# A change to a kernel

A Trainium2 kernel in Tile for eight cores. Each change is traced through the code before it is run; then its result is given, and at the end why.

## The inputs

From the reference program:

~~~python
kernel_name = 'mk_seq_preln_d1_jaxref_r4_3f6865'
~~~

The reference program's inputs, by name, type and shape, before any split over the cores:

~~~text
L0_attn_x: bfloat16 [8, 1024, 256]
L0_attn_Wq: bfloat16 [256, 256]
L0_attn_bq: bfloat16 [256]
L0_attn_Wk: bfloat16 [256, 256]
L0_attn_bk: bfloat16 [256]
L0_attn_Wv: bfloat16 [256, 256]
L0_attn_bv: bfloat16 [256]
L0_attn_Wo: bfloat16 [256, 256]
L0_attn_bo: bfloat16 [256]
L0_attn_dp_w1: bfloat16 [256, 128]
L0_attn_dp_b1: bfloat16 [128]
L0_attn_ln_g: bfloat16 [128]
L0_attn_ln_b: bfloat16 [128]
L0_attn_dp_w2: bfloat16 [128, 1]
L0_attn_dp_b2: bfloat16 [1]
L0_attn_g_w1: bfloat16 [1, 16]
L0_attn_g_b1: bfloat16 [16]
L0_attn_g_w2: bfloat16 [16, 1]
L0_attn_g_b2: bfloat16 [1]
L0_ffn_gate_w: bfloat16 [8, 256]
L0_ffn_gate_bias: bfloat16 [8]
L0_ffn_w1: bfloat16 [8, 128, 256]
L0_ffn_w2: bfloat16 [8, 256, 128]
L0_ffn_w3: bfloat16 [8, 128, 256]
L0_ffn_shared_gate_w: bfloat16 [256, 256]
L0_ffn_shared_up_w: bfloat16 [256, 256]
L0_ffn_shared_down_w: bfloat16 [256, 256]
~~~

## The kernel

This version passes the check below.

~~~python
import concourse.bass as bass
import concourse.tile as tile
from concourse import mybir
from concourse.kernels.custom_comms.mesh import tile_mesh_allgather_device
from concourse.masks import make_identity
BF = mybir.dt.bfloat16
HF = mybir.dt.float16
F32 = mybir.dt.float32
ACTF = mybir.ActivationFunctionType
ALU = mybir.AluOpType
AX = mybir.AxisListType
S = 1024
E = 256
NB = 8
H = 16
EPS = 1e-5
SHIFT = 24.0
GROUPS = [list(range(8))]
def input_shard_spec():
    w = ("core_a", "core_b", "hbm")
    return {
        "L0_attn_x": (w, None, None),
        "L0_ffn_w1": (w, None, None),
        "L0_ffn_w2": (w, None, None),
        "L0_ffn_w3": (w, None, None),
        "L0_ffn_shared_gate_w": (w, None),
        "L0_ffn_shared_up_w": (w, None),
        "L0_ffn_shared_down_w": (w, None),
    }
CHUNKS = [(0, 2), (2, 2), (4, 2), (6, 1), (7, 1)]
LAG = 2
def kernel(tc, ins, outs):
    nc = tc.nc
    out = outs[0]
    a = {k[len("L0_attn_"):]: v[:] for k, v in ins.items() if k.startswith("L0_attn_")}
    f = {k[len("L0_ffn_"):]: v[:] for k, v in ins.items() if k.startswith("L0_ffn_")}
    V, G, A, T = nc.vector, nc.gpsimd, nc.scalar, nc.tensor
    with (
        tc.sbuf_pool(name="const", bufs=1) as cp,
        tc.sbuf_pool(name="big", bufs=1) as bp,
        tc.sbuf_pool(name="work", bufs=2) as wp,
        tc.sbuf_pool(name="pp", bufs=16) as ppool,
        tc.tile_pool(name="dr", bufs=2, space=bass.MemoryType.DRAM) as drp,
        tc.psum_pool(name="ps_s", bufs=2) as ps_s,
        tc.psum_pool(name="ps_o", bufs=1) as ps_o,
        tc.psum_pool(name="ps_f", bufs=2) as ps_f,
        tc.psum_pool(name="ps_a", bufs=1) as ps_a,
    ):
        def pf(shape, dt=F32):
            return ps_f.tile(shape, dt, name="pf", tag="pf")
        def pa(shape, dt=F32):
            return ps_a.tile(shape, dt, name="pa", tag="pa")
        x_sb = bp.tile([128, NB, E], BF, name="x_sb")
        xr = a["x"][0].rearrange("(b p) e -> p b e", p=128)
        def load(eng, name, shape, src):
            t = cp.tile(shape, BF, name=name)
            eng.dma_start(out=t[:], in_=src)
            return t
        def bcast(eng, name, n, src):
            t = cp.tile([128, n], BF, name=name)
            eng.dma_start(out=t[:], in_=src.partition_broadcast(128))
            return t
        SY, AC = nc.sync, nc.scalar
        SY.dma_start(out=x_sb[:, 0:2, :], in_=xr[:, 0:2, :])
        wk = load(AC, "wk", [128, 2, E], a["Wk"].rearrange("(k p) d -> p k d", p=128))
        wq = load(SY, "wq", [128, 2, E], a["Wq"].rearrange("(k p) d -> p k d", p=128))
        AC.dma_start(out=x_sb[:, 2:8, :], in_=xr[:, 2:8, :])
        bk = load(SY, "bk", [128, 2], a["bk"].rearrange("(c p) -> p c", p=128))
        bq = load(SY, "bq", [128, 2], a["bq"].rearrange("(c p) -> p c", p=128))
        wvh = cp.tile([128, 2, 384], BF, name="wvh")
        AC.dma_start(out=wvh[:, :, 256:384], in_=a["dp_w1"].rearrange("(k p) d -> p k d", p=128))
        SY.dma_start(out=wvh[:, :, 0:256], in_=a["Wv"].rearrange("(k p) d -> p k d", p=128))
        bvh = cp.tile([128, 384], BF, name="bvh")
        SY.dma_start(out=bvh[:, 256:384], in_=a["dp_b1"].partition_broadcast(128))
        SY.dma_start(out=bvh[:, 0:256], in_=a["bv"].partition_broadcast(128))
        w1n = load(SY, "w1n", [128, E], f["w1"][0])
        w3n = load(SY, "w3n", [128, E], f["w3"][0])
        w2n = load(SY, "w2n", [128, 2, 128], f["w2"][0].rearrange("(j p) f -> p j f", p=128))
        shn = cp.tile([96, E], BF, name="shn")
        for i, n_ in enumerate(("shared_gate_w", "shared_up_w", "shared_down_w")):
            SY.dma_start(out=shn[32 * i:32 * i + 32, :], in_=f[n_])
        lng = bcast(SY, "lng", 128, a["ln_g"])
        lnb = bcast(SY, "lnb", 128, a["ln_b"])
        dpw2 = bcast(SY, "dpw2", 128, a["dp_w2"].rearrange("h o -> (h o)"))
        dpb2 = bcast(SY, "dpb2", 1, a["dp_b2"])
        gw1 = bcast(SY, "gw1", 16, a["g_w1"].rearrange("o h -> (o h)"))
        gb1 = bcast(SY, "gb1", 16, a["g_b1"])
        gw2 = bcast(SY, "gw2", 16, a["g_w2"].rearrange("h o -> (h o)"))
        gb2 = bcast(SY, "gb2", 1, a["g_b2"])
        bo = bcast(SY, "bo", E, a["bo"])
        wo = load(SY, "wo", [128, 2, E], a["Wo"].rearrange("(k p) d -> p k d", p=128))
        gbias = bcast(SY, "gbias", 8, f["gate_bias"])
        gwn = load(SY, "gwn", [8, E], f["gate_w"])
        mhalf = cp.tile([128, 8], F32, name="mhalf")
        G.memset(mhalf[:], -0.5)
        ident = cp.tile([128, 128], BF, name="ident")
        make_identity(nc, ident[:])
        identh = cp.tile([128, 128], HF, name="identh")
        G.tensor_copy(identh[:], ident[:])
        nshift = cp.tile([128, 1], F32, name="nshift")
        G.memset(nshift[:], -SHIFT)
        hm = cp.tile([128, 8, 256], HF, name="hm")
        G.memset(hm[:], 1.0)
        G.affine_select(out=hm[:], in_=hm[:], pattern=[[-16, 8], [0, 256]], compare_op=ALU.is_ge, fill=0.0, base=0, channel_multiplier=1)
        G.affine_select(out=hm[:], in_=hm[:], pattern=[[16, 8], [0, 256]], compare_op=ALU.is_ge, fill=0.0, base=15, channel_multiplier=-1)
        low8 = cp.tile([128, 8, 8], F32, name="low8")
        up8 = cp.tile([128, 8, 8], F32, name="up8")
        for t_, sgn_ in ((low8, 1), (up8, -1)):
            G.memset(t_[:], 1.0)
            G.affine_select(out=t_[:], in_=t_[:], pattern=[[sgn_, 8], [-sgn_, 8]], compare_op=ALU.is_gt, fill=0.0, base=0, channel_multiplier=0)
        bqf = cp.tile([128, 2], F32, name="bqf")
        bkf = cp.tile([128, 2], F32, name="bkf")
        gb2f = cp.tile([128, 1], F32, name="gb2f")
        def rstd_of(var, n, name):
            r = wp.tile([128, n], F32, name=name)
            ve = wp.tile([128, n], F32, name=name + "e")
            V.tensor_scalar(ve[:], var, EPS, None, ALU.add)
            G.tensor_tensor(r[:], ve[:], mhalf[:, 0:n], ALU.pow)
            return r
        xnT = bp.tile([128, 2, S], HF, name="xnT")
        kT = bp.tile([128, 2, S], HF, name="kT")
        qm = [bp.tile([128, 8, S], HF, name=f"qm{c}") for c in range(2)]
        def unit(u, on_act):
            t0 = u * 256
            mv = wp.tile([128, 2, 2], F32, name="mv")
            for bi in range(2):
                st = wp.tile([128, 6], F32, name="st", bufs=4)
                V.bn_stats(out=st[:], in_=x_sb[:, 2 * u + bi, :])
                V.bn_aggr(out=mv[:, bi, :], in_=st[:])
            rs = rstd_of(mv[:, :, 1], 2, "rs")
            xn = wp.tile([128, 2, E], HF, name="xn")
            for bi in range(2):
                V.tensor_scalar(xn[:, bi, :], x_sb[:, 2 * u + bi, :], mv[:, bi, 0:1], rs[:, bi:bi + 1], ALU.subtract, ALU.mult)
            pt = pf([128, 2, 256], HF)
            for j in range(2):
                for bi in range(2):
                    T.transpose(pt[:, j, bi * 128:(bi + 1) * 128], xn[:, bi, j * 128:(j + 1) * 128], identh[:])
            if on_act:
                A.copy(xnT[:, :, t0:t0 + 256], pt[:])
            else:
                V.tensor_copy(xnT[:, :, t0:t0 + 256], pt[:])
            for w, bias, is_k in ((wk, bkf, True), (wq, bqf, False)):
                p = pf([128, 2, 256], F32)
                for c in range(2):
                    for k in range(2):
                        T.matmul(p[:, c, :], w[:, k, c * 128:(c + 1) * 128], xnT[:, k, t0:t0 + 256], start=(k == 0), stop=(k == 1))
                q = None if is_k else wp.tile([128, 2, 256], HF, name="q")
                for c in range(2):
                    dst = kT[:, c, t0:t0 + 256] if is_k else q[:, c, :]
                    if on_act and is_k:
                        A.activation(dst, p[:, c, :], ACTF.Identity, bias=bias[:, c:c + 1])
                    else:
                        V.tensor_scalar(dst, p[:, c, :], bias[:, c:c + 1], None, ALU.add)
                if not is_k:
                    for c in range(2):
                        V.tensor_tensor(qm[c][:, :, t0:t0 + 256], q[:, c, None, :].to_broadcast([128, 8, 256]), hm[:], ALU.mult)
        vp = bp.tile([128, NB, H, 17], HF, name="vp")
        gate = bp.tile([128, NB], F32, name="gate")
        vtmp = bp.tile([128, NB, 256], HF, name="vtmp")
        hn = bp.tile([128, NB, 128], HF, name="hn")
        hbs = bp.tile([128, NB, 128], F32, name="hbs")
        mvh = bp.tile([128, NB, 2], F32, name="mvh")
        def vh_block(b):
            p = pf([128, 384], F32)
            for k in range(2):
                T.matmul(p[:], xnT[:, k, b * 128:(b + 1) * 128], wvh[:, k, :], start=(k == 0), stop=(k == 1))
            hb = hbs[:, b, :]
            V.tensor_tensor(hb, p[:, 256:384], bvh[:, 256:384], ALU.add)
            V.tensor_tensor(vtmp[:, b, :], p[:, 0:256], bvh[:, 0:256], ALU.add)
            st = wp.tile([128, 6], F32, name="sth", bufs=4)
            V.bn_stats(out=st[:], in_=hb)
            V.bn_aggr(out=mvh[:, b, :], in_=st[:])
        def gate_path():
            r = rstd_of(mvh[:, :, 1], 8, "rh")
            for b in range(NB):
                V.tensor_scalar(hn[:, b, :], hbs[:, b, :], mvh[:, b, 0:1], r[:, b:b + 1], ALU.subtract, ALU.mult)
            hg = wp.tile([128, NB, 128], HF, name="hg", bufs=1)
            V.tensor_tensor(hg[:], hn[:], lng[:, None, :].to_broadcast([128, NB, 128]), ALU.mult)
            V.tensor_tensor(hg[:], hg[:], lnb[:, None, :].to_broadcast([128, NB, 128]), ALU.add)
            hgel = wp.tile([128, NB, 128], HF, name="hgel", bufs=1)
            A.activation(hgel[:], hg[:], ACTF.Gelu)
            V.tensor_tensor(hgel[:], hgel[:], dpw2[:, None, :].to_broadcast([128, NB, 128]), ALU.mult)
            dr = wp.tile([128, NB], F32, name="dr", bufs=1)
            V.tensor_reduce(dr[:], hgel[:], AX.X, ALU.add)
            V.tensor_scalar(dr[:], dr[:], dpb2[:, 0:1], None, ALU.add)
            g1 = wp.tile([128, NB, 16], F32, name="g1", bufs=1)
            V.tensor_tensor(g1[:], dr[:, :, None].to_broadcast([128, NB, 16]), gw1[:, None, :].to_broadcast([128, NB, 16]), ALU.mult)
            V.tensor_tensor(g1[:], g1[:], gb1[:, None, :].to_broadcast([128, NB, 16]), ALU.add)
            g2 = wp.tile([128, NB, 16], F32, name="g2", bufs=1)
            A.activation(g2[:], g1[:], ACTF.Gelu)
            V.tensor_tensor(g2[:], g2[:], gw2[:, None, :].to_broadcast([128, NB, 16]), ALU.mult)
            g3 = wp.tile([128, NB], F32, name="g3", bufs=1)
            V.tensor_reduce(g3[:], g2[:], AX.X, ALU.add)
            A.activation(gate[:], g3[:], ACTF.Tanh, bias=gb2f[:])
            for b in range(NB):
                V.tensor_scalar(vp[:, b, :, 0:16], vtmp[:, b, :].rearrange("p (h d) -> p h d", d=16), gate[:, b:b + 1], None, ALU.mult)
        wmine = bp.tile([128, 960], BF, name="wmine")
        wall = bp.tile([128, 8, 960], BF, name="wall")
        gwT = bp.tile([128, 2, 8], BF, name="gwT")
        wsh = bp.tile([128, 2, 2, 256], BF, name="wsh")
        def weight_prep():
            p = pa([128, 960], BF)
            for i, s_ in enumerate([w1n[:, 0:128], w1n[:, 128:256], w3n[:, 0:128], w3n[:, 128:256], w2n[:, 0, :], w2n[:, 1, :]]):
                T.transpose(p[:, i * 128:(i + 1) * 128], s_, ident[:])
            for j in range(2):
                T.transpose(p[:, 768 + j * 96:768 + (j + 1) * 96], shn[:, j * 128:(j + 1) * 128], ident[0:96, 0:96])
            V.tensor_copy(wmine[:], p[:])
            tile_mesh_allgather_device(tc, wall[:], wmine[:], "R p f -> S p R f", replica_groups=GROUPS)
            for j in range(2):
                for i in range(2):
                    o = 768 + j * 96 + i * 32
                    G.tensor_copy(wsh[:, i, j, :].rearrange("p (r f) -> p r f", f=32), wall[:, :, o:o + 32])
            p2 = pa([128, 2, 8], BF)
            for j in range(2):
                T.transpose(p2[:, j, :], gwn[:, j * 128:(j + 1) * 128], ident[0:8, 0:8])
            V.tensor_copy(gwT[:], p2[:])
        def up_w(e, which, j):
            if e < 8:
                o = which * 256 + j * 128
                return wall[:, e, o:o + 128]
            k = e - 8
            return wsh[:, which, j, k * 128:(k + 1) * 128]
        def down_w(e):
            if e < 8:
                return wall[:, e, 512:768]
            o = 768 + (e - 8) * 96 + 64
            return wall[:, :, o:o + 32]
        x2 = bp.tile([128, NB, E], F32, name="x2")
        oT = bp.tile([128, 2, S], HF, name="oT")
        fin = bp.tile([128, NB, E], BF, name="fin")
        def tiles_of(ci):
            qb0, nqb = CHUNKS[ci]
            for c in range(2):
                for kb in range(qb0 + nqb):
                    skip = max(0, kb - qb0)
                    w = (nqb - skip) * 128
                    per = 1024 // w
                    for h0 in range(0, 8, per):
                        yield (ci, c, kb, skip, w, list(range(h0, h0 + per)))
        def qk_exp(t):
            ci, c, kb, skip, w, hs = t
            qb0, nqb = CHUNKS[ci]
            qs = (qb0 + skip) * 128
            n = len(hs)
            s = ps_s.tile([128, n, w], F32, name="s", tag="s")
            per = 512 // w
            for h0 in range(0, n, per):
                T.matmul(s[:, h0:h0 + per, :], kT[:, c, kb * 128:(kb + 1) * 128],
                         qm[c][:, hs[h0]:hs[h0] + per, qs:qs + w], start=True, stop=True)
            p = ppool.tile([128, n, w], BF, name="p", tag="p")
            A.activation(p[:], s[:], ACTF.Exp, bias=nshift[:], scale=0.25)
            if kb >= qb0:
                G.affine_select(out=p[:, :, 0:128], in_=p[:, :, 0:128], pattern=[[0, n], [1, 128]],
                                compare_op=ALU.is_ge, fill=0.0, base=0, channel_multiplier=-1)
            return p
        obs = {}
        def pv(t, p):
            ci, c, kb, skip, w, hs = t
            qb0, nqb = CHUNKS[ci]
            first = (ci, c) not in obs
            if first:
                obs[(ci, c)] = ps_o.tile([128, nqb, 8, 17], F32, name="ob", tag="ob")
            ob = obs[(ci, c)]
            for hi, h in enumerate(hs):
                for qi in range(nqb - skip):
                    qb = qi + skip
                    T.matmul(ob[:, qb, h, :], p[:, hi, qi * 128:(qi + 1) * 128], vp[:, kb, c * 8 + h, :],
                             start=first, stop=(kb == qb0 + qb), skip_group_check=True)
                    first = False
            if kb == qb0 + nqb - 1 and hs[-1] == 7:
                rc = wp.tile([128, nqb, 8], F32, name="rc")
                V.reciprocal(rc[:], ob[:, :, :, 16])
                on = wp.tile([128, nqb, 8, 16], HF, name="on")
                V.tensor_tensor(on[:], ob[:, :, :, 0:16], rc[:, :, :, None].to_broadcast([128, nqb, 8, 16]), ALU.mult)
                pt = pa([128, nqb * 128], HF)
                for qb in range(nqb):
                    T.transpose(pt[:, qb * 128:(qb + 1) * 128], on[:, qb].rearrange("p h d -> p (h d)"), identh[:])
                V.tensor_copy(oT[:, c, qb0 * 128:(qb0 + nqb) * 128], pt[:])
                return c == 1
            return False
        def post(ci):
            qb0, nqb = CHUNKS[ci]
            n = nqb * 128
            mv = wp.tile([128, nqb, 2], F32, name="mv2")
            for qb in range(nqb):
                b = qb0 + qb
                p = pa([128, E], F32)
                for c in range(2):
                    T.matmul(p[:], oT[:, c, b * 128:(b + 1) * 128], wo[:, c, :], start=(c == 0), stop=(c == 1))
                V.tensor_tensor(x2[:, b, :], p[:], x2[:, b, :], ALU.add)
                st = wp.tile([128, 6], F32, name="st2", bufs=4)
                V.bn_stats(out=st[:], in_=x2[:, b, :])
                V.bn_aggr(out=mv[:, qb, :], in_=st[:])
                yield
            rs = rstd_of(mv[:, :, 1], nqb, "rs2")
            yn = wp.tile([128, nqb, E], HF, name="yn")
            for qb in range(nqb):
                V.tensor_scalar(yn[:, qb, :], x2[:, qb0 + qb, :], mv[:, qb, 0:1], rs[:, qb:qb + 1], ALU.subtract, ALU.mult)
            pt = pa([128, 2, n], HF)
            for j in range(2):
                for qb in range(nqb):
                    T.transpose(pt[:, j, qb * 128:(qb + 1) * 128], yn[:, qb, j * 128:(j + 1) * 128], identh[:])
            yT = wp.tile([128, 2, n], HF, name="yT")
            V.tensor_copy(yT[:], pt[:])
            yield
            pl = pa([128, nqb, 8], F32)
            for qb in range(nqb):
                for j in range(2):
                    T.matmul(pl[:, qb, :], yT[:, j, qb * 128:(qb + 1) * 128], gwT[:, j, :], start=(j == 0), stop=(j == 1))
            sg = wp.tile([128, nqb, 8], F32, name="sg")
            A.activation(sg[:], pl[:], ACTF.Tanh, scale=0.5)
            V.tensor_scalar(sg[:], sg[:], 0.5, 0.5, ALU.mult, ALU.add)
            sc = wp.tile([128, nqb, 8], F32, name="sc")
            V.tensor_tensor(sc[:], sg[:], gbias[:, None, :].to_broadcast([128, nqb, 8]), ALU.add)
            sc4 = sc[:].rearrange("p b (g k) -> p b g k", k=2)
            gs = wp.tile([128, nqb, 4], F32, name="gs")
            V.tensor_tensor(gs[:], sc4[:, :, :, 0], sc4[:, :, :, 1], ALU.add)
            def rank(v, m, nm):
                d = wp.tile([128, nqb, m, m], F32, name=nm + "d")
                V.tensor_tensor(d[:], v[:, :, None, :].to_broadcast([128, nqb, m, m]), v[:, :, :, None].to_broadcast([128, nqb, m, m]), ALU.subtract)
                l = wp.tile([128, nqb, m, m], F32, name=nm + "l")
                u_ = wp.tile([128, nqb, m, m], F32, name=nm + "u")
                for qb in range(nqb):
                    V.scalar_tensor_tensor(l[:, qb], d[:, qb], 0.0, low8[:, 0:m, 0:m], ALU.is_ge, ALU.mult)
                    V.scalar_tensor_tensor(u_[:, qb], d[:, qb], 0.0, up8[:, 0:m, 0:m], ALU.is_gt, ALU.mult)
                V.tensor_tensor(l[:], l[:], u_[:], ALU.add)
                r = wp.tile([128, nqb, m], F32, name=nm + "r")
                V.tensor_reduce(r[:], l[:], AX.X, ALU.add)
                return r
            gr = rank(gs[:], 4, "gr")
            yield
            tmp = wp.tile([128, nqb, 4, 2], F32, name="tmpv")
            V.scalar_tensor_tensor(tmp[:], gr[:, :, :, None].to_broadcast([128, nqb, 4, 2]), 1.5, sc4, ALU.is_lt, ALU.mult)
            er = rank(tmp[:].rearrange("p b g k -> p b (g k)"), 8, "er")
            yield
            ws = wp.tile([128, nqb, 8], F32, name="ws")
            V.scalar_tensor_tensor(ws[:], er[:], 1.5, sg[:], ALU.is_lt, ALU.mult)
            den = wp.tile([128, nqb], F32, name="den")
            V.tensor_reduce(den[:], ws[:], AX.X, ALU.add)
            V.tensor_scalar(den[:], den[:], 1e-20, None, ALU.add)
            V.reciprocal(den[:], den[:])
            ew = wp.tile([128, nqb, 8], HF, name="ew")
            V.scalar_tensor_tensor(ew[:], ws[:], 1.25, den[:, :, None].to_broadcast([128, nqb, 8]), ALU.mult, ALU.mult)
            pe = pa([8, n], HF)
            for qb in range(nqb):
                T.transpose(pe[:, qb * 128:(qb + 1) * 128], ew[:, qb, :], identh[:])
            ewT = wp.tile([8, n], HF, name="ewT")
            V.tensor_copy(ewT[:], pe[:])
            ewd = drp.tile([8, n], HF, name="ewd")
            SY.dma_start(out=ewd[:], in_=ewT[:])
            ewb = wp.tile([128, 8, n], HF, name="ewb")
            SY.dma_start(out=ewb[:], in_=ewd[:].rearrange("e t -> (e t)").partition_broadcast(128).rearrange("p (e t) -> p e t", e=8))
            yield
            g = 256 // n
            u = wp.tile([128, 10, n], BF, name="u")
            for e0 in [8, 9][::g] + list(range(0, 8, g)):
                pp_ = pf([128, 2, g, n], F32)
                for ee in range(g):
                    for which in range(2):
                        for j in range(2):
                            T.matmul(pp_[:, which, ee, :], up_w(e0 + ee, which, j), yT[:, j, :], start=(j == 0), stop=(j == 1))
                th = wp.tile([128, g, n], HF, name="th", bufs=3)
                A.activation(th[:], pp_[:, 0], ACTF.Tanh, scale=0.5)
                v1 = wp.tile([128, g, n], F32, name="v1", bufs=3)
                if e0 >= 8:
                    V.scalar_tensor_tensor(v1[:], th[:], 1.0, pp_[:, 0], ALU.add, ALU.mult)
                    V.scalar_tensor_tensor(u[:, e0:e0 + g, :], v1[:], 0.5, pp_[:, 1], ALU.mult, ALU.mult)
                else:
                    V.scalar_tensor_tensor(v1[:], th[:], 1.0, pp_[:, 0], ALU.add, ALU.mult)
                    v2 = wp.tile([128, g, n], F32, name="v2", bufs=3)
                    V.tensor_tensor(v2[:], v1[:], pp_[:, 1], ALU.mult)
                    G.tensor_tensor(u[:, e0:e0 + g, :], v2[:], ewb[:, e0:e0 + g, :], ALU.mult)
                yield
            py = pf([128, nqb, E], F32)
            for qb in range(nqb):
                for k in range(10):
                    T.matmul(py[:, qb, :], u[:, k, qb * 128:(qb + 1) * 128], down_w(k), start=(k == 0), stop=(k == 9))
            V.tensor_tensor(fin[:, qb0:qb0 + nqb, :], py[:], x2[:, qb0:qb0 + nqb, :], ALU.add)
            yield
            every = wp.tile([128, 8, nqb * E], BF, name="every", bufs=2)
            mine = fin[:, qb0:qb0 + nqb, :].rearrange("p b e -> p (b e)")
            tile_mesh_allgather_device(tc, every[:], mine, "R p f -> S p R f", replica_groups=GROUPS)
            for qb in range(nqb):
                t0 = (qb0 + qb) * 128
                SY.dma_start(out=out[:, t0:t0 + 128, :].rearrange("r p e -> p r e"),
                             in_=every[:, :, qb * E:(qb + 1) * E])
            yield
        V.tensor_copy(bkf[:], bk[:])
        V.tensor_copy(bqf[:], bq[:])
        unit(0, True)
        G.memset(vp[:, :, :, 16:17], 1.0)
        aux = []
        pend = []
        def pull(k):
            while k > 0 and aux:
                try:
                    next(aux[0])
                    k -= 1
                except StopIteration:
                    aux.pop(0)
        def flush(limit):
            while len(pend) > limit:
                t, p = pend.pop(0)
                if pv(t, p):
                    aux.append(post(t[0]))
        for ci in range(len(CHUNKS)):
            for t in tiles_of(ci):
                p = qk_exp(t)
                pend.append((t, p))
                if ci > 0:
                    flush(LAG)
                    pull(2)
            if ci == 0:
                for u_ in range(1, 4):
                    unit(u_, False)
                for b in range(NB):
                    vh_block(b)
                V.tensor_copy(gb2f[:], gb2[:])
                gate_path()
                weight_prep()
                for b in range(NB):
                    G.tensor_tensor(x2[:, b, :], x_sb[:, b, :], bo[:], ALU.add)
        flush(0)
        pull(10 ** 6)
~~~

## The check

Each version is built for the chip and then run in the instruction-level simulator with its race detector on. The run must end, and the outputs must be finite and agree with the reference within bounds. A version can fail by a data race, a semaphore race, a deadlock, NaN or inf, wrong values, a read of memory that it has not written, or a refusal by the build. The simulator fills memory that was never written with NaN and refuses most reads of bytes that still belong to an earlier tile. Tile gives a tile its slot at its first write; tiles of one tag take their slots in the order in which the code first writes them, while other ready work may be reordered; a deadlock over slots is found when the kernel is built. The race detector takes semaphore waits and drains, with what follows from them, as order. Queue order serves between TensorE's matmuls and transposes, except in the row-tile case below; on another engine it does not order a compute instruction's write after an earlier compute instruction's read, whatever the distance. It also counts as data races, when nothing orders them, two engines on one PSUM bank and 32-partition quadrant, reads included; two matmuls from different row tiles of one tiling mode into one bank and quadrant; and two Pool instructions in which different Q7 cores both read or both write the same 16 partitions, the cores being counted from each operand's start partition. A wait on an engine's compute instruction covers its earlier compute instructions. Most reads of SBUF or PSUM bytes last written under another tensor's name are refused, padding included.

## Change 1, to the kernel above

~~~diff
--- before.py
+++ after.py
@@ -39,7 +39,7 @@
         tc.sbuf_pool(name="const", bufs=1) as cp,
         tc.sbuf_pool(name="big", bufs=1) as bp,
         tc.sbuf_pool(name="work", bufs=2) as wp,
-        tc.sbuf_pool(name="pp", bufs=16) as ppool,
+        tc.sbuf_pool(name="pp", bufs=24) as ppool,
         tc.tile_pool(name="dr", bufs=2, space=bass.MemoryType.DRAM) as drp,
         tc.psum_pool(name="ps_s", bufs=2) as ps_s,
         tc.psum_pool(name="ps_o", bufs=1) as ps_o,
@@ -63,32 +63,33 @@
         SY, AC = nc.sync, nc.scalar
         SY.dma_start(out=x_sb[:, 0:2, :], in_=xr[:, 0:2, :])
         wk = load(AC, "wk", [128, 2, E], a["Wk"].rearrange("(k p) d -> p k d", p=128))
+        bk = load(SY, "bk", [128, 2], a["bk"].rearrange("(c p) -> p c", p=128))
         wq = load(SY, "wq", [128, 2, E], a["Wq"].rearrange("(k p) d -> p k d", p=128))
         AC.dma_start(out=x_sb[:, 2:8, :], in_=xr[:, 2:8, :])
-        bk = load(SY, "bk", [128, 2], a["bk"].rearrange("(c p) -> p c", p=128))
         bq = load(SY, "bq", [128, 2], a["bq"].rearrange("(c p) -> p c", p=128))
         wvh = cp.tile([128, 2, 384], BF, name="wvh")
         AC.dma_start(out=wvh[:, :, 256:384], in_=a["dp_w1"].rearrange("(k p) d -> p k d", p=128))
         SY.dma_start(out=wvh[:, :, 0:256], in_=a["Wv"].rearrange("(k p) d -> p k d", p=128))
         bvh = cp.tile([128, 384], BF, name="bvh")
-        SY.dma_start(out=bvh[:, 256:384], in_=a["dp_b1"].partition_broadcast(128))
+        AC.dma_start(out=bvh[:, 256:384], in_=a["dp_b1"].partition_broadcast(128))
         SY.dma_start(out=bvh[:, 0:256], in_=a["bv"].partition_broadcast(128))
+        gv = cp.tile([128, 3], BF, name="gv")
+        SY.dma_start(out=gv[:, 0:1], in_=a["ln_g"].rearrange("(p o) -> p o", o=1))
+        SY.dma_start(out=gv[:, 1:2], in_=a["ln_b"].rearrange("(p o) -> p o", o=1))
+        SY.dma_start(out=gv[:, 2:3], in_=a["dp_w2"])
+        dpb2 = bcast(SY, "dpb2", 1, a["dp_b2"])
+        gw1 = bcast(SY, "gw1", 16, a["g_w1"].rearrange("o h -> (o h)"))
+        gb1 = bcast(SY, "gb1", 16, a["g_b1"])
+        gw2 = bcast(SY, "gw2", 16, a["g_w2"].rearrange("h o -> (h o)"))
+        gb2 = bcast(SY, "gb2", 1, a["g_b2"])
+        wo = load(SY, "wo", [128, 2, E], a["Wo"].rearrange("(k p) d -> p k d", p=128))
+        bo = bcast(SY, "bo", E, a["bo"])
         w1n = load(SY, "w1n", [128, E], f["w1"][0])
         w3n = load(SY, "w3n", [128, E], f["w3"][0])
         w2n = load(SY, "w2n", [128, 2, 128], f["w2"][0].rearrange("(j p) f -> p j f", p=128))
         shn = cp.tile([96, E], BF, name="shn")
         for i, n_ in enumerate(("shared_gate_w", "shared_up_w", "shared_down_w")):
             SY.dma_start(out=shn[32 * i:32 * i + 32, :], in_=f[n_])
-        lng = bcast(SY, "lng", 128, a["ln_g"])
-        lnb = bcast(SY, "lnb", 128, a["ln_b"])
-        dpw2 = bcast(SY, "dpw2", 128, a["dp_w2"].rearrange("h o -> (h o)"))
-        dpb2 = bcast(SY, "dpb2", 1, a["dp_b2"])
-        gw1 = bcast(SY, "gw1", 16, a["g_w1"].rearrange("o h -> (o h)"))
-        gb1 = bcast(SY, "gb1", 16, a["g_b1"])
-        gw2 = bcast(SY, "gw2", 16, a["g_w2"].rearrange("h o -> (h o)"))
-        gb2 = bcast(SY, "gb2", 1, a["g_b2"])
-        bo = bcast(SY, "bo", E, a["bo"])
-        wo = load(SY, "wo", [128, 2, E], a["Wo"].rearrange("(k p) d -> p k d", p=128))
         gbias = bcast(SY, "gbias", 8, f["gate_bias"])
         gwn = load(SY, "gwn", [8, E], f["gate_w"])
         mhalf = cp.tile([128, 8], F32, name="mhalf")
@@ -99,18 +100,14 @@
         G.tensor_copy(identh[:], ident[:])
         nshift = cp.tile([128, 1], F32, name="nshift")
         G.memset(nshift[:], -SHIFT)
+        hm8 = cp.tile([128, 8], HF, name="hm8")
+        G.memset(hm8[:], 1.0)
+        G.affine_select(out=hm8[:], in_=hm8[:], pattern=[[-16, 8]], compare_op=ALU.is_ge, fill=0.0, base=0, channel_multiplier=1)
+        G.affine_select(out=hm8[:], in_=hm8[:], pattern=[[16, 8]], compare_op=ALU.is_ge, fill=0.0, base=15, channel_multiplier=-1)
         hm = cp.tile([128, 8, 256], HF, name="hm")
-        G.memset(hm[:], 1.0)
-        G.affine_select(out=hm[:], in_=hm[:], pattern=[[-16, 8], [0, 256]], compare_op=ALU.is_ge, fill=0.0, base=0, channel_multiplier=1)
-        G.affine_select(out=hm[:], in_=hm[:], pattern=[[16, 8], [0, 256]], compare_op=ALU.is_ge, fill=0.0, base=15, channel_multiplier=-1)
-        low8 = cp.tile([128, 8, 8], F32, name="low8")
-        up8 = cp.tile([128, 8, 8], F32, name="up8")
-        for t_, sgn_ in ((low8, 1), (up8, -1)):
-            G.memset(t_[:], 1.0)
-            G.affine_select(out=t_[:], in_=t_[:], pattern=[[sgn_, 8], [-sgn_, 8]], compare_op=ALU.is_gt, fill=0.0, base=0, channel_multiplier=0)
-        bqf = cp.tile([128, 2], F32, name="bqf")
+        V.tensor_copy(hm[:], hm8[:, :, None].to_broadcast([128, 8, 256]))
         bkf = cp.tile([128, 2], F32, name="bkf")
-        gb2f = cp.tile([128, 1], F32, name="gb2f")
+        gvf = cp.tile([128, 2], F32, name="gvf")
         def rstd_of(var, n, name):
             r = wp.tile([128, n], F32, name=name)
             ve = wp.tile([128, n], F32, name=name + "e")
@@ -120,69 +117,72 @@
         xnT = bp.tile([128, 2, S], HF, name="xnT")
         kT = bp.tile([128, 2, S], HF, name="kT")
         qm = [bp.tile([128, 8, S], HF, name=f"qm{c}") for c in range(2)]
-        def unit(u, on_act):
+        def ln_units(u0, nu, on_act):
+            nb = 2 * nu
+            mv = wp.tile([128, nb, 2], F32, name=f"mv{nu}", bufs=1)
+            for bi in range(nb):
+                st = wp.tile([128, 6], F32, name="st", bufs=4)
+                V.bn_stats(out=st[:], in_=x_sb[:, 2 * u0 + bi, :])
+                V.bn_aggr(out=mv[:, bi, :], in_=st[:])
+            rs = rstd_of(mv[:, :, 1], nb, f"rs{nu}")
+            for u in range(nu):
+                t0 = (u0 + u) * 256
+                xn = wp.tile([128, 2, E], HF, name="xn")
+                for bi in range(2):
+                    i = 2 * u + bi
+                    V.tensor_scalar(xn[:, bi, :], x_sb[:, 2 * u0 + i, :], mv[:, i, 0:1], rs[:, i:i + 1], ALU.subtract, ALU.mult)
+                pt = pf([128, 2, 256], HF)
+                for j in range(2):
+                    for bi in range(2):
+                        T.transpose(pt[:, j, bi * 128:(bi + 1) * 128], xn[:, bi, j * 128:(j + 1) * 128], identh[:])
+                if on_act:
+                    A.copy(xnT[:, :, t0:t0 + 256], pt[:])
+                else:
+                    V.tensor_copy(xnT[:, :, t0:t0 + 256], pt[:])
+        def qk_unit(u, on_act):
             t0 = u * 256
-            mv = wp.tile([128, 2, 2], F32, name="mv")
-            for bi in range(2):
-                st = wp.tile([128, 6], F32, name="st", bufs=4)
-                V.bn_stats(out=st[:], in_=x_sb[:, 2 * u + bi, :])
-                V.bn_aggr(out=mv[:, bi, :], in_=st[:])
-            rs = rstd_of(mv[:, :, 1], 2, "rs")
-            xn = wp.tile([128, 2, E], HF, name="xn")
-            for bi in range(2):
-                V.tensor_scalar(xn[:, bi, :], x_sb[:, 2 * u + bi, :], mv[:, bi, 0:1], rs[:, bi:bi + 1], ALU.subtract, ALU.mult)
-            pt = pf([128, 2, 256], HF)
-            for j in range(2):
-                for bi in range(2):
-                    T.transpose(pt[:, j, bi * 128:(bi + 1) * 128], xn[:, bi, j * 128:(j + 1) * 128], identh[:])
-            if on_act:
-                A.copy(xnT[:, :, t0:t0 + 256], pt[:])
-            else:
-                V.tensor_copy(xnT[:, :, t0:t0 + 256], pt[:])
-            for w, bias, is_k in ((wk, bkf, True), (wq, bqf, False)):
+            for w, bias, is_k in ((wk, bk, True), (wq, bq, False)):
                 p = pf([128, 2, 256], F32)
                 for c in range(2):
                     for k in range(2):
                         T.matmul(p[:, c, :], w[:, k, c * 128:(c + 1) * 128], xnT[:, k, t0:t0 + 256], start=(k == 0), stop=(k == 1))
-                q = None if is_k else wp.tile([128, 2, 256], HF, name="q")
-                for c in range(2):
-                    dst = kT[:, c, t0:t0 + 256] if is_k else q[:, c, :]
-                    if on_act and is_k:
-                        A.activation(dst, p[:, c, :], ACTF.Identity, bias=bias[:, c:c + 1])
-                    else:
-                        V.tensor_scalar(dst, p[:, c, :], bias[:, c:c + 1], None, ALU.add)
-                if not is_k:
+                if is_k and on_act:
+                    for c in range(2):
+                        A.activation(kT[:, c, t0:t0 + 256], p[:, c, :], ACTF.Identity, bias=bkf[:, c:c + 1])
+                elif is_k:
+                    V.tensor_tensor(kT[:, :, t0:t0 + 256], p[:], bias[:, :, None].to_broadcast([128, 2, 256]), ALU.add)
+                else:
+                    q = wp.tile([128, 2, 256], HF, name="q")
+                    V.tensor_tensor(q[:], p[:], bias[:, :, None].to_broadcast([128, 2, 256]), ALU.add)
                     for c in range(2):
                         V.tensor_tensor(qm[c][:, :, t0:t0 + 256], q[:, c, None, :].to_broadcast([128, 8, 256]), hm[:], ALU.mult)
         vp = bp.tile([128, NB, H, 17], HF, name="vp")
         gate = bp.tile([128, NB], F32, name="gate")
-        vtmp = bp.tile([128, NB, 256], HF, name="vtmp")
-        hn = bp.tile([128, NB, 128], HF, name="hn")
-        hbs = bp.tile([128, NB, 128], F32, name="hbs")
+        hv = bp.tile([128, NB, 384], HF, name="hv")
         mvh = bp.tile([128, NB, 2], F32, name="mvh")
         def vh_block(b):
             p = pf([128, 384], F32)
             for k in range(2):
                 T.matmul(p[:], xnT[:, k, b * 128:(b + 1) * 128], wvh[:, k, :], start=(k == 0), stop=(k == 1))
-            hb = hbs[:, b, :]
-            V.tensor_tensor(hb, p[:, 256:384], bvh[:, 256:384], ALU.add)
-            V.tensor_tensor(vtmp[:, b, :], p[:, 0:256], bvh[:, 0:256], ALU.add)
+            V.tensor_tensor(hv[:, b, :], p[:], bvh[:], ALU.add)
             st = wp.tile([128, 6], F32, name="sth", bufs=4)
-            V.bn_stats(out=st[:], in_=hb)
+            V.bn_stats(out=st[:], in_=hv[:, b, 256:384])
             V.bn_aggr(out=mvh[:, b, :], in_=st[:])
         def gate_path():
+            V.tensor_copy(gvf[:], gv[:, 0:2])
             r = rstd_of(mvh[:, :, 1], 8, "rh")
+            pt = pa([128, NB, 128], HF)
             for b in range(NB):
-                V.tensor_scalar(hn[:, b, :], hbs[:, b, :], mvh[:, b, 0:1], r[:, b:b + 1], ALU.subtract, ALU.mult)
+                hn = wp.tile([128, 128], HF, name="hn", bufs=3)
+                V.tensor_scalar(hn[:], hv[:, b, 256:384], mvh[:, b, 0:1], r[:, b:b + 1], ALU.subtract, ALU.mult)
+                T.transpose(pt[:, b, :], hn[:], identh[:])
             hg = wp.tile([128, NB, 128], HF, name="hg", bufs=1)
-            V.tensor_tensor(hg[:], hn[:], lng[:, None, :].to_broadcast([128, NB, 128]), ALU.mult)
-            V.tensor_tensor(hg[:], hg[:], lnb[:, None, :].to_broadcast([128, NB, 128]), ALU.add)
-            hgel = wp.tile([128, NB, 128], HF, name="hgel", bufs=1)
-            A.activation(hgel[:], hg[:], ACTF.Gelu)
-            V.tensor_tensor(hgel[:], hgel[:], dpw2[:, None, :].to_broadcast([128, NB, 128]), ALU.mult)
+            A.activation(hg[:], pt[:], ACTF.Gelu, scale=gvf[:, 0:1], bias=gvf[:, 1:2])
+            pd = pf([128, NB], F32)
+            for b in range(NB):
+                T.matmul(pd[:, b:b + 1], hg[:, b, :], gv[:, 2:3], start=True, stop=True)
             dr = wp.tile([128, NB], F32, name="dr", bufs=1)
-            V.tensor_reduce(dr[:], hgel[:], AX.X, ALU.add)
-            V.tensor_scalar(dr[:], dr[:], dpb2[:, 0:1], None, ALU.add)
+            V.tensor_scalar(dr[:], pd[:], dpb2[:, 0:1], None, ALU.add)
             g1 = wp.tile([128, NB, 16], F32, name="g1", bufs=1)
             V.tensor_tensor(g1[:], dr[:, :, None].to_broadcast([128, NB, 16]), gw1[:, None, :].to_broadcast([128, NB, 16]), ALU.mult)
             V.tensor_tensor(g1[:], g1[:], gb1[:, None, :].to_broadcast([128, NB, 16]), ALU.add)
@@ -191,12 +191,23 @@
             V.tensor_tensor(g2[:], g2[:], gw2[:, None, :].to_broadcast([128, NB, 16]), ALU.mult)
             g3 = wp.tile([128, NB], F32, name="g3", bufs=1)
             V.tensor_reduce(g3[:], g2[:], AX.X, ALU.add)
-            A.activation(gate[:], g3[:], ACTF.Tanh, bias=gb2f[:])
-            for b in range(NB):
-                V.tensor_scalar(vp[:, b, :, 0:16], vtmp[:, b, :].rearrange("p (h d) -> p h d", d=16), gate[:, b:b + 1], None, ALU.mult)
+            V.tensor_scalar(g3[:], g3[:], gb2[:, 0:1], None, ALU.add)
+            A.activation(gate[:], g3[:], ACTF.Tanh)
+            for b in range(4):
+                V.tensor_scalar(vp[:, b, :, 0:16], hv[:, b, 0:256].rearrange("p (h d) -> p h d", d=16), gate[:, b:b + 1], None, ALU.mult)
+            for b in range(4, 8):
+                G.tensor_tensor(vp[:, b, :, 0:16], hv[:, b, 0:256].rearrange("p (h d) -> p h d", d=16),
+                                gate[:, b:b + 1, None].to_broadcast([128, 16, 16]), ALU.mult)
         wmine = bp.tile([128, 960], BF, name="wmine")
         wall = bp.tile([128, 8, 960], BF, name="wall")
         gwT = bp.tile([128, 2, 8], BF, name="gwT")
+        thr8 = cp.tile([128, 8, 8], F32, name="thr8")
+        sel = cp.tile([8, 8, 128], HF, name="sel")
+        def late_consts():
+            G.memset(thr8[:], 0.0)
+            G.affine_select(out=thr8[:], in_=thr8[:], pattern=[[-1, 8], [1, 8]], compare_op=ALU.is_ge, fill=-1e-37, base=0, channel_multiplier=0)
+            G.memset(sel[:], 1.0)
+            G.affine_select(out=sel[:], in_=sel[:], pattern=[[-1, 8], [0, 128]], compare_op=ALU.is_equal, fill=0.0, base=0, channel_multiplier=1)
         wsh = bp.tile([128, 2, 2, 256], BF, name="wsh")
         def weight_prep():
             p = pa([128, 960], BF)
@@ -281,6 +292,7 @@
         def post(ci):
             qb0, nqb = CHUNKS[ci]
             n = nqb * 128
+            tail = ci == len(CHUNKS) - 1
             mv = wp.tile([128, nqb, 2], F32, name="mv2")
             for qb in range(nqb):
                 b = qb0 + qb
@@ -318,14 +330,9 @@
             def rank(v, m, nm):
                 d = wp.tile([128, nqb, m, m], F32, name=nm + "d")
                 V.tensor_tensor(d[:], v[:, :, None, :].to_broadcast([128, nqb, m, m]), v[:, :, :, None].to_broadcast([128, nqb, m, m]), ALU.subtract)
-                l = wp.tile([128, nqb, m, m], F32, name=nm + "l")
-                u_ = wp.tile([128, nqb, m, m], F32, name=nm + "u")
-                for qb in range(nqb):
-                    V.scalar_tensor_tensor(l[:, qb], d[:, qb], 0.0, low8[:, 0:m, 0:m], ALU.is_ge, ALU.mult)
-                    V.scalar_tensor_tensor(u_[:, qb], d[:, qb], 0.0, up8[:, 0:m, 0:m], ALU.is_gt, ALU.mult)
-                V.tensor_tensor(l[:], l[:], u_[:], ALU.add)
+                V.tensor_tensor(d[:], d[:], thr8[:, None, 0:m, 0:m].to_broadcast([128, nqb, m, m]), ALU.is_gt)
                 r = wp.tile([128, nqb, m], F32, name=nm + "r")
-                V.tensor_reduce(r[:], l[:], AX.X, ALU.add)
+                V.tensor_reduce(r[:], d[:], AX.X, ALU.add)
                 return r
             gr = rank(gs[:], 4, "gr")
             yield
@@ -346,38 +353,51 @@
                 T.transpose(pe[:, qb * 128:(qb + 1) * 128], ew[:, qb, :], identh[:])
             ewT = wp.tile([8, n], HF, name="ewT")
             V.tensor_copy(ewT[:], pe[:])
-            ewd = drp.tile([8, n], HF, name="ewd")
-            SY.dma_start(out=ewd[:], in_=ewT[:])
-            ewb = wp.tile([128, 8, n], HF, name="ewb")
-            SY.dma_start(out=ewb[:], in_=ewd[:].rearrange("e t -> (e t)").partition_broadcast(128).rearrange("p (e t) -> p e t", e=8))
-            yield
-            g = 256 // n
+            if not tail:
+                ewd = drp.tile([8, n], HF, name="ewd")
+                SY.dma_start(out=ewd[:], in_=ewT[:])
+                ewb = wp.tile([128, 8, n], HF, name="ewb")
+                SY.dma_start(out=ewb[:], in_=ewd[:].rearrange("e t -> (e t)").partition_broadcast(128).rearrange("p (e t) -> p e t", e=8))
+            yield
             u = wp.tile([128, 10, n], BF, name="u")
-            for e0 in [8, 9][::g] + list(range(0, 8, g)):
-                pp_ = pf([128, 2, g, n], F32)
+            if tail:
+                groups = [(8, 2), (0, 4), (4, 4)]
+            else:
+                g = 256 // n
+                groups = [(e0, g) for e0 in [8, 9][::g] + list(range(0, 8, g))]
+            for e0, g in groups:
+                if tail:
+                    pp_ = ps_s.tile([128, 2, g, n], F32, name="s", tag="s")
+                else:
+                    pp_ = pf([128, 2, g, n], F32)
                 for ee in range(g):
                     for which in range(2):
                         for j in range(2):
                             T.matmul(pp_[:, which, ee, :], up_w(e0 + ee, which, j), yT[:, j, :], start=(j == 0), stop=(j == 1))
-                th = wp.tile([128, g, n], HF, name="th", bufs=3)
+                th = wp.tile([128, g, n], HF, name="th%d" % g, bufs=3)
                 A.activation(th[:], pp_[:, 0], ACTF.Tanh, scale=0.5)
-                v1 = wp.tile([128, g, n], F32, name="v1", bufs=3)
+                v1 = wp.tile([128, g, n], F32, name="v1%d" % g, bufs=3)
+                V.scalar_tensor_tensor(v1[:], th[:], 1.0, pp_[:, 0], ALU.add, ALU.mult)
                 if e0 >= 8:
-                    V.scalar_tensor_tensor(v1[:], th[:], 1.0, pp_[:, 0], ALU.add, ALU.mult)
                     V.scalar_tensor_tensor(u[:, e0:e0 + g, :], v1[:], 0.5, pp_[:, 1], ALU.mult, ALU.mult)
                 else:
-                    V.scalar_tensor_tensor(v1[:], th[:], 1.0, pp_[:, 0], ALU.add, ALU.mult)
-                    v2 = wp.tile([128, g, n], F32, name="v2", bufs=3)
+                    v2 = wp.tile([128, g, n], F32, name="v2%d" % g, bufs=3)
                     V.tensor_tensor(v2[:], v1[:], pp_[:, 1], ALU.mult)
-                    G.tensor_tensor(u[:, e0:e0 + g, :], v2[:], ewb[:, e0:e0 + g, :], ALU.mult)
+                    if tail:
+                        eb = pf([128, g, n], F32)
+                        for ee in range(g):
+                            T.matmul(eb[:, ee, :], sel[:, e0 + ee, :], ewT[:], start=True, stop=True)
+                        V.tensor_tensor(u[:, e0:e0 + g, :], v2[:], eb[:], ALU.mult)
+                    else:
+                        G.tensor_tensor(u[:, e0:e0 + g, :], v2[:], ewb[:, e0:e0 + g, :], ALU.mult)
                 yield
-            py = pf([128, nqb, E], F32)
-            for qb in range(nqb):
-                for k in range(10):
-                    T.matmul(py[:, qb, :], u[:, k, qb * 128:(qb + 1) * 128], down_w(k), start=(k == 0), stop=(k == 9))
+            py = pa([128, nqb, E], F32) if tail else pf([128, nqb, E], F32)
+            for qb in range(nqb):
+                for k in [8, 9] + list(range(8)):
+                    T.matmul(py[:, qb, :], u[:, k, qb * 128:(qb + 1) * 128], down_w(k), start=(k == 8), stop=(k == 7))
             V.tensor_tensor(fin[:, qb0:qb0 + nqb, :], py[:], x2[:, qb0:qb0 + nqb, :], ALU.add)
             yield
-            every = wp.tile([128, 8, nqb * E], BF, name="every", bufs=2)
+            every = wp.tile([128, 8, nqb * E], BF, name="every", bufs=3)
             mine = fin[:, qb0:qb0 + nqb, :].rearrange("p b e -> p (b e)")
             tile_mesh_allgather_device(tc, every[:], mine, "R p f -> S p R f", replica_groups=GROUPS)
             for qb in range(nqb):
@@ -386,8 +406,8 @@
                              in_=every[:, :, qb * E:(qb + 1) * E])
             yield
         V.tensor_copy(bkf[:], bk[:])
-        V.tensor_copy(bqf[:], bq[:])
-        unit(0, True)
+        ln_units(0, 1, True)
+        qk_unit(0, True)
         G.memset(vp[:, :, :, 16:17], 1.0)
         aux = []
         pend = []
@@ -411,12 +431,14 @@
                     flush(LAG)
                     pull(2)
             if ci == 0:
-                for u_ in range(1, 4):
-                    unit(u_, False)
+                ln_units(1, 3, False)
+                qk_unit(1, False)
                 for b in range(NB):
                     vh_block(b)
-                V.tensor_copy(gb2f[:], gb2[:])
                 gate_path()
+                qk_unit(2, False)
+                qk_unit(3, False)
+                late_consts()
                 weight_prep()
                 for b in range(NB):
                     G.tensor_tensor(x2[:, b, :], x_sb[:, b, :], bo[:], ALU.add)
~~~

### Trace

1. The diff in order.
- `pp` goes from `bufs=16` to 24.
- Input loads are reordered. `bvh[:, 256:384]` moves to the ACT queue. `gv` [128,3] replaces `lng`, `lnb`, `dpw2`.
- `hm` is built on VectorE from `hm8`. `low8`, `up8`, `bqf`, `gb2f` go; `gvf` comes.
- `unit` splits into `ln_units` (tags `mv1`, `mv3`, `rs1`, `rs3`) and `qk_unit`.
- `hv` [128,8,384] HF replaces `vtmp`, `hn`, `hbs`.
- `gate_path` transposes `hn` into a `pa` tile, applies Gelu with pointer scale and bias, then eight matmuls into `pd`. Four blocks of `vp` are written by GpSimd.
- `thr8` and `sel` are new; `rank` uses one comparison.
- A tail branch in `post`: groups of 2, 4, 4 in the `s` tag, `eb` by matmul, `py` in `pa`. Tags become `th%d`, `v1%d`, `v2%d`.
- `every` goes from 2 to 3 buffers.
- The driver moves units 2 and 3 after `gate_path`.

2. PSUM: does every tile fit its slot? `s` is 4 KiB, two slots, 4 banks; `ob` is 1088 B, 1 bank; `pf` 2 banks; `pa` 1 bank. The total is 8. The tail `pp_` at g=4 is 2·4·128·4 = 4096 B, with `which` 0 and 1 in separate banks. The gate `pt` is 8·128·2 = 2048 B, `eb` 2048 B, `py` 1024 B. All fit.

3. Slots over time: can the tail's use of `s` wait on itself? `post(4)` is appended only by `flush(0)`, after the last `qk_exp`, and each `pp_` is read to the end within its own trip. The single `pa` slot is read by `hg` before `weight_prep` writes it, and `pe` is read by `ewT` before `py` is written. No cycle appears.

4. Gate path: is the transposed form the same function? `pt[h, b, t]` holds the normalised values. `scale=gvf[:, 0:1], bias=gvf[:, 1:2]` apply ln_g and ln_b per hidden unit, as partitions now are. `T.matmul(pd[:, b:b + 1], hg[:, b, :], gv[:, 2:3], ...)` contracts over h and leaves tokens on partitions. Each column is one `start=True` matmul; the Trainium skill's PSUM page says that such a start clears bits and not data, so the earlier columns survive. The values agree.

5. `rank`: d[i,j] = v_j − v_i. The select value is −i+j, so for j ≥ i the threshold stays 0 and d > 0 counts; for j < i it is −1e-37, so d = 0 counts too. The diagonal gives 0 > 0, false. This is the old `low8`/`up8` rule.

6. `sel`: p − e == 0 keeps 1, so `eb[m, ee, t]` = `ewT[e0+ee, t]`. K is 8 at partition 0 for all of them, one row tile. `late_consts()` writes `sel` and `thr8` before any `post` runs. VectorE takes one PSUM input there (`eb`) and one SBUF input (`v2`).

7. GpSimd's `vp` writes read `hv` and `gate`, both SBUF, and touch columns 0:16, apart from the memset of column 16. `py` runs k = 8, 9, 0..7 with start at 8 and stop at 7, which is a proper chain. `mhalf[:, 0:6]` lies inside its 8 columns. These close.

8. Space: several growths are large, so bytes per partition are added, small tiles padded to 32 B. First the tags: `load` names every tile through one variable `t` in a pool with `bufs=1` while all stay live, so a slot set goes by the given name. `th1`, `th2`, `th4` are therefore separate.

9. `const`: wk, wq 2048; wvh 1536; bvh 768; wo 1024; bo, w1n, w3n, w2n 2048; shn, gwn 1024; ident and identh 512; hm 4096; thr8 256; sel 2048; fourteen small tiles 448. Sum 15808.
`big`: x_sb, xnT, kT 12288; qm 2·16384 = 32768; vp 4352; gate 32; hv 6144; mvh 64; wmine 1920; wall 15360; gwT 32; wsh 2048; x2 8192; oT and fin 8192. Sum 91392.
`pp`: every tile has n·w = 1024 BF elements, 2048 B; times 24 is 49152.

10. `work`: `every` 8·512·2 = 8192, times 3, is 24576. The expert group: chunks 0 to 2 have n=256, g=1; chunk 3 has n=128, g=2; the tail uses 2 and 4. `th` takes 3·(512+512+1024) = 6144; `v1` takes 3·(1024+1024+2048) = 12288; `v2` the same. That is 30720. `u` 10240, `ewb` 8192, `ewT` 1024, `yn`, `yT` 4096, `xn`, `q` 4096, `hg` 2048, `hn` 768, `g1`, `g2` 1024, `on` 1024, `erd` 1024, the remaining small ones about 2400. Sum about 91200.

11. Total: 15808 + 91392 + 49152 + 91200 = about 247550 B. The Trainium skill's SBUF page gives 224 KiB active per partition, 229376 B, and about 208 KiB usable after the descriptor scratch, 212992 B. The sum is over the first by about 18 KB and the second by about 34 KB.

12. Is the counting sound against the passing kernel? Going back: pp −16384; every −8192; the expert group 30720 to 7680, −23040; sel and thr8 against low8, up8, lng, lnb, dpw2, about −1000; hv against vtmp, hn and hbs, +4096; hgel and the rank tiles against hn, about +3800. That gives about 206.9 KB (decimal), under 212992 by some 6 KB, so the method agrees with a kernel that builds. If the three expert tags shared one set each, the saving would be 15360 B, and about 232200 would still exceed 229376.

13. Weighing: the rewritten arithmetic, the PSUM use and the orders all close. The pools are open together for the whole kernel, and no line ends one early, so the SBUF demand stands on every schedule and is met at the build, ahead of any run. The forecast is a refusal for lack of SBUF space; the remaining doubt is whether the allocator counts slots as added here.

Verdict before the run: the build refuses it (chance of passing: 11 in 100).

### Result

The version was refused by the build.

~~~text
ValueError: Not enough space for pool "pp" with 48 kb per partition, max_allocated=0 in MemoryType.SB. There was 14.0625 kb per partition left
Pool allocated at kernel.py:51
~~~

## Trying a fix

Steps 8 to 11 found this. The message's 48 kb is step 9's 24 slots of `pp`; the 14.0625 kb left matches 208 KiB less step 11's other pools. Some 33.94 KiB must go: the split `th`, `v1`, `v2` tags, the third `every`, and six `pp` slots.

~~~diff
--- before.py
+++ after.py
@@ -40,5 +40,5 @@
         tc.sbuf_pool(name="big", bufs=1) as bp,
         tc.sbuf_pool(name="work", bufs=2) as wp,
-        tc.sbuf_pool(name="pp", bufs=24) as ppool,
+        tc.sbuf_pool(name="pp", bufs=18) as ppool,
         tc.tile_pool(name="dr", bufs=2, space=bass.MemoryType.DRAM) as drp,
         tc.psum_pool(name="ps_s", bufs=2) as ps_s,
@@ -375,12 +375,12 @@
                         for j in range(2):
                             T.matmul(pp_[:, which, ee, :], up_w(e0 + ee, which, j), yT[:, j, :], start=(j == 0), stop=(j == 1))
-                th = wp.tile([128, g, n], HF, name="th%d" % g, bufs=3)
+                th = wp.tile([128, g, n], HF, name="th", bufs=2)
                 A.activation(th[:], pp_[:, 0], ACTF.Tanh, scale=0.5)
-                v1 = wp.tile([128, g, n], F32, name="v1%d" % g, bufs=3)
+                v1 = wp.tile([128, g, n], F32, name="v1", bufs=2)
                 V.scalar_tensor_tensor(v1[:], th[:], 1.0, pp_[:, 0], ALU.add, ALU.mult)
                 if e0 >= 8:
                     V.scalar_tensor_tensor(u[:, e0:e0 + g, :], v1[:], 0.5, pp_[:, 1], ALU.mult, ALU.mult)
                 else:
-                    v2 = wp.tile([128, g, n], F32, name="v2%d" % g, bufs=3)
+                    v2 = wp.tile([128, g, n], F32, name="v2", bufs=2)
                     V.tensor_tensor(v2[:], v1[:], pp_[:, 1], ALU.mult)
                     if tail:
@@ -398,5 +398,5 @@
             V.tensor_tensor(fin[:, qb0:qb0 + nqb, :], py[:], x2[:, qb0:qb0 + nqb, :], ALU.add)
             yield
-            every = wp.tile([128, 8, nqb * E], BF, name="every", bufs=3)
+            every = wp.tile([128, 8, nqb * E], BF, name="every", bufs=2)
             mine = fin[:, qb0:qb0 + nqb, :].rearrange("p b e -> p (b e)")
             tile_mesh_allgather_device(tc, every[:], mine, "R p f -> S p R f", replica_groups=GROUPS)
~~~

The expert tags fall from 30 to 10 KiB and `every` from 24 to 16, so 14.0625 grows to 42.0625 KiB; `pp` now takes 36, leaving about 6. Only six `pp` tiles are pending before the first `pv`, and each expert tile is consumed within its trip, so fewer slots should close no cycle. The remaining doubt is a fault that the refusal hid in the gate path or the tail. Chance of passing: 79 in 100.

The patched version passed the check.

The pass confirms that 18 `pp` slots fit and that no second fault showed; the patched version was not run on a chip. The patch cures the fault for the check but gives up six `pp` slots, the third `every` and one expert buffer. Writing `v2` in place over `v1` would free 4096 B more. "Only six" is false: pending are chunk 0's six tiles and chunk 1's first. Nor do the message's figures demand six `pp` slots fewer: with 42.0625 KiB left, 21 slots would take 42, so three of the six are margin.

## Why change 1 failed

A pool's slots must fit in what the pools opened before it have left of the partition; the message shows this rule, and the Trainium skill's SBUF page gives the roughly 208 KiB usable. Before the change, 16 `pp` slots, two `every` buffers and one slot set each for `th`, `v1` and `v2`, 7680 B together, kept the demand inside it.

On a chip. The build refuses this version, so no program exists and nothing reaches a chip.

The trace in hindsight. Steps 8 to 11 decided it. Their sums for `const`, `big` and `work` come to 198400 B, 192 B below the 198592 B that 208 KiB less 14.0625 kb implies, and the predicted excess of about 34 KB matches the real 34752 B.

The refusal settles the doubt left in step 13, whether slots count as added there, and bears out step 8's inference that each given name has its own slot set: with shared sets, step 12's saving of 15360 B would have left more than 14.0625 kb. The trace named no second fault, and the patched version's pass showed none. Step 1 is loose in one point: only `qk_unit(2, False)` and `qk_unit(3, False)` move after `gate_path()`; `ln_units(1, 3, False)` stays before it, and `vh_block` needs its `xnT`.

To carry over. When a change raises `bufs`, adds or enlarges tiles, or puts a varying value into tile names, add up the bytes of every slot set that the names create, over all values, and compare the sum of the open pools with the usable partition.
